# A change to a kernel

A Trainium2 kernel in raw Bass. Each change is traced through the code before it is run; then its result is given, and at the end why.

## The inputs

From the reference program:

~~~python
kernel_name = 'mk_adaln_d1_jaxref_r4_5ee368'
~~~

The reference program's inputs, by name, type and shape:

~~~text
L0_attn_x: float32 [4, 512, 512]
L0_attn_wq: float32 [512, 3072]
L0_attn_wkv_a: float32 [512, 192]
L0_attn_wkv_b: float32 [128, 4096]
L0_attn_wo: float32 [2048, 512]
L0_ffn_wa: float32 [512, 16]
L0_ffn_rg: float32 [16, 512, 256]
L0_ffn_rgb: float32 [16, 256]
L0_ffn_rw1: float32 [16, 512, 256]
L0_ffn_rb1: float32 [16, 256]
L0_ffn_rw2: float32 [16, 256, 512]
L0_ffn_rb2: float32 [16, 512]
L0_ffn_sg: float32 [2, 512, 256]
L0_ffn_sgb: float32 [2, 256]
L0_ffn_sw1: float32 [2, 512, 256]
L0_ffn_sb1: float32 [2, 256]
L0_ffn_sw2: float32 [2, 256, 512]
L0_ffn_sb2: float32 [2, 512]
L0_c: float32 [4, 512]
L0_wmod: float32 [512, 3072]
~~~

## The kernel

This version passes the check below. Parts that the changes do not touch are left out, as marked.

~~~python
from contextlib import ExitStack
import numpy as np
import concourse.bass as bass
from concourse import mybir
ALU = mybir.AluOpType
ACT = mybir.ActivationFunctionType
AX = mybir.AxisListType
F32 = mybir.dt.float32
F32R = mybir.dt.float32r
BF16 = mybir.dt.bfloat16
I32 = mybir.dt.int32
U32 = mybir.dt.uint32
B, S, D = 4, 512, 512
H, NOPE, ROPE, VD, LORA = 16, 128, 64, 128, 128
E, SH, F = 16, 2, 256
P = 128
DC = D // P
FC = F // P
TB = S // P
NT = B * TB
# ... lines 21 to 26 stand in the diff
PB = P
NBLK = (B * S * TOP - E) // PB + E
NE = E + SH
VECS = 6
class Chain:
    def __init__(self, eng, sem, base=0):
        self.eng, self.sem, self.base, self.n = eng, sem, base, 0
# ... lines 34 to 39 left out
class Kernel:
    def __init__(self, nc, ctx, ins, out):
# ... lines 42 to 47 left out
        self.hT_d = d("hT_d", [B, P, DC, 2, S], F32)
        self.cT_d = d("cT_d", [B, P, 2, S], F32)
        self.kpe_d = d("kpe_d", [B, P, 2, S], F32)
        self.c_d = d("c_d", [B, P, TB, 2, P], F32)
        self.qpe_d = d("qpe_d", [B, H * HALF // P, P, P // HALF, S], F32)
        self.mhl_d = d("mhl_d", [H // 2, P, 2, 2, D], F32)
        self.w1s_d = d("w1s_d", [NE, P, DC, 2, 2 * F], F32)
        self.w2s_d = d("w2s_d", [NE, P, FC, 2, D], F32)
# ... lines 56 to 58 left out
        self.h2_d = d("h2_d", [B * S, D], F32)
        self.h2T_d = d("h2T_d", [P, DC, 2, S], F32)
        self.y_d = d("y_d", [NBLK * PB, D], F32)
        self.ident = self.sb("ident", [P, P], F32)
    def sb(self, name, shape, dt, ctx=None):
        return (ctx or self.ctx).enter_context(self.nc.sbuf_tensor(name, shape, dt))
    def ps(self, name, shape, dt, ctx):
        return ctx.enter_context(self.nc.psum_tensor(name, shape, dt))
    def sem(self, name):
        self.sems.append(self.nc.alloc_semaphore(name=name))
        return self.sems[-1]
# ... lines 70 to 73 left out
def split3(nc, out, pairs):
    last = None
    for n, (sh, sl, mh, ml) in enumerate(pairs):
# ... lines 77 to 80 left out
class Front:
    def __init__(self, K, ctx):
        sb = lambda n, s, d: K.sb(n, s, d, ctx)
# ... lines 84 to 96 left out
    def stats(self, nc, dve, b, x, seen):
# ... lines 98 to 103 left out
        dve.sem_inc(self.step_v, 1)
# ... lines 105 to 131 left out
        self.K = K
# ... lines 133 to 158 left out
        sb = lambda n, s, d: K.sb(n, s, d, ctx)
# ... lines 160 to 170 left out
def stage_front(K, N, X, A, W, modcol):
# ... lines 172 to 184 left out
    with ExitStack() as ctx:
        sb = lambda n, s, d: K.sb(n, s, d, ctx)
# ... lines 187 to 206 left out
        px, pc = K.banks[:, 0], K.banks[:, 1]
# ... lines 208 to 212 left out
        h_hi, h_full, h_lo = K.sem("p_h_hi"), K.sem("p_h_full"), K.sem("p_h_lo")
# ... lines 214 to 231 left out
        def sync(sp, late):
# ... lines 233 to 252 left out
            def store_h(b):
                sp.wait_ge(h_hi, b * DC + DC)
                sp.wait_ge(h_lo, b * DC + DC)
# ... lines 256 to 331 left out
        def gpsimd(pool):
# ... lines 333 to 336 left out
            def q_low(b, g):
                pool.wait_ge(q_hi, b * NG + g + 1)
                nc.gpsimd.tensor_tensor(qs[:, g % 2, 1::2], qr[:, g % 2], qs[:, g % 2, 0::2].bitcast(F32),
                                        ALU.subtract).then_inc(q_lo, 1)
# ... lines 341 to 343 left out
            nc.gpsimd.memset(X.mask[:, 0:S - P], 0.0).then_inc(mask_z, 1)
            pool.wait_ge(mask_in, 16)
            nc.gpsimd.tensor_copy(X.mask[:, S - P:S], maskf).then_inc(mask_z, 1)
# ... lines 347 to 356 left out
        def scalar(act):
            def h_high(b, c):
                v = b % 2
                act.wait_ge(x_t, b * DC + c + 1)
                if c == 0:
                    act.wait_ge(mc_ok, b + 1)
                act.wait_ge(out_h[v], b // 2 * 16 + 16)
                nc.scalar.activation(hT[v][:, c, 0], px[:, c % 2], ACT.Identity, bias=mc[:, v, 0, c:c + 1],
                                     scale=mc[:, v, 1, c:c + 1]).then_inc(h_hi, 1)
            def q_high(b, g):
                act.wait_ge(rot, b * NG + g + 2)
                act.wait_ge(out_q[g % 2], (b * 2 + g // 2) * 16 + 16)
                nc.scalar.activation(qs[:, g % 2, 0::2], qr[:, g % 2], ACT.Copy).then_inc(q_hi, 1)
            def take(h):
                act.wait_ge(tr, h + 1)
                nc.scalar.activation(W.wqT[:, :], pw, ACT.Copy).then_inc(ev, 1)
                nc.scalar.activation(W.kvT[:, :], pm[:, 0:KVD], ACT.Copy).then_inc(ev, 1)
            def high(h):
# ... lines 375 to 378 left out
                nc.scalar.activation(W.hl[:, u, 0], pw, ACT.Copy).then_inc(s_hi, 1)
                nc.scalar.activation(W.ml[:, u, 0], pm, ACT.Copy).then_inc(s_hi, 1)
            def latents(b):
# ... lines 382 to 384 left out
                nc.scalar.activation(ck(b, 0)[:, 0], pc[:, 0], ACT.Copy).then_inc(c_hi, 1)
            def rope_key(b):
                act.wait_ge(k_rot, b + 1)
                nc.scalar.activation(ck(b, 1)[:, 0], kr, ACT.Copy).then_inc(k_hi, 1)
            def turned(b):
# ... lines 390 to 392 left out
                nc.scalar.activation(cr(b)[:, :, 0], pc[:, 0].rearrange("p (t n) -> p t n", t=TB), ACT.Copy).then_inc(r_hi, 1)
            for u in range(2):
                act.sem_inc(out_h[u], 16)
                act.sem_inc(out_q[u], 16)
            act.sem_inc(out_k, KST)
            act.sem_inc(out_c, 16)
# ... lines 399 to 401 left out
            nc.scalar.activation(wc[:, :, 0, 0:P], wcst[:, :, 0:LORA], ACT.Copy).then_inc(w_hi, 1)
            for e in range(2):
                part = wcst[:, :, LORA + e:NC:2]
                for i in range(2):
                    o = P + (e * 2 + i) * HALF
                    nc.scalar.activation(wc[:, :, 0, o:o + HALF], part, ACT.Copy).then_inc(w_hi, 1)
# ... lines 408 to 414 left out
            for c in range(DC):
                for e in range(2):
                    nc.scalar.activation(wpe[:, c, 0, :, e].rearrange("p g (h r) -> p g h r", r=HALF),
                                         wst[:, c, e::2].rearrange("p (g h r) -> p g h r", h=GH, r=HALF),
                                         ACT.Copy).then_inc(w_hi, 1)
# ... lines 420 to 439 left out
        def last_query(act):
            act.wait_ge(rot, B * NG + 1)
            act.wait_ge(out_q[1], B * NG // 2 * 16)
            nc.scalar.activation(qs[:, 1, 0::2], qr[:, 1], ACT.Copy).then_inc(q_hi, 1)
        def vector(dve):
# ... lines 445 to 452 left out
            def h_whole_low(b, c):
                v = b % 2
                dve.wait_ge(h_hi, b * DC + c + 1)
# ... lines 456 to 458 left out
                nc.vector.tensor_tensor(hT[v][:, c, 1], hf[:, c % 2], hT[v][:, c, 0].bitcast(F32), ALU.subtract).then_inc(h_lo, 1)
            def low(h):
                u = h % 2
                dve.wait_ge(s_hi, 2 * h + 1)
                nc.vector.tensor_tensor(W.hl[:, u, 1], pw, W.hl[:, u, 0].bitcast(F32), ALU.subtract).then_inc(s_lo, 1)
                dve.wait_ge(s_hi, 2 * h + 2)
                nc.vector.tensor_tensor(W.ml[:, u, 1], pm, W.ml[:, u, 0].bitcast(F32), ALU.subtract).then_inc(s_lo, 1)
            def mod_row(v):
# ... lines 467 to 476 left out
                dve.sem_inc(mod_ok, 1)
            def latents(b):
                dve.wait_ge(c_hi, b + 1)
                nc.vector.tensor_tensor(ck(b, 0)[:, 1], pc[:, 0], ck(b, 0)[:, 0].bitcast(F32), ALU.subtract).then_inc(c_lo, 1)
# ... lines 481 to 488 left out
            def rope_key_low(b):
                dve.wait_ge(k_hi, b + 1)
                nc.vector.tensor_tensor(ck(b, 1)[:, 1], kr, ck(b, 1)[:, 0].bitcast(F32), ALU.subtract).then_inc(k_lo, 1)
            def turned(b):
                dve.wait_ge(r_hi, b + 1)
                nc.vector.tensor_tensor(cr(b)[:, :, 1], pc[:, 0].rearrange("p (t n) -> p t n", t=TB),
                                        cr(b)[:, :, 0].bitcast(F32), ALU.subtract).then_inc(r_lo, 1)
# ... lines 496 to 502 left out
            dve.sem_inc(q_rd, 2)
            for credit in (r_lo, k_rd, rot):
                dve.sem_inc(credit, 1)
# ... lines 506 to 514 left out
            nc.vector.tensor_tensor(wc[:, :, 1, 0:P], wcst[:, :, 0:LORA], wc[:, :, 0, 0:P].bitcast(F32), ALU.subtract).then_inc(w_lo, 1)
            for e in range(2):
                part = wcst[:, :, LORA + e:NC:2]
                for i in range(2):
                    o = P + (e * 2 + i) * HALF
                    nc.vector.tensor_tensor(wc[:, :, 1, o:o + HALF], part, wc[:, :, 0, o:o + HALF].bitcast(F32),
                                            ALU.subtract).then_inc(w_lo, 1)
# ... lines 522 to 531 left out
            for c in range(DC):
                for e in range(2):
                    dve.wait_ge(w_hi, 5 + c * 2 + e + 1)
                    v_ = lambda s: wpe[:, c, s, :, e].rearrange("p g (h r) -> p g h r", r=HALF)
                    nc.vector.tensor_tensor(v_(1), wst[:, c, e::2].rearrange("p (g h r) -> p g h r", h=GH, r=HALF),
                                            v_(0).bitcast(F32), ALU.subtract).then_inc(w_lo, 1)
# ... lines 538 to 562 left out
        def tensor(pe):
# ... lines 564 to 635 left out
            for b in range(FEW):
                pe.wait_ge(h_lo, b * DC + DC)
# ... lines 638 to 659 left out
            pe.wait_ge(h_lo, b * DC + DC)
# ... lines 661 to 671 left out
class SecondNorm:
    def __init__(self, K, ctx):
        self.K = K
        sb = lambda n, s, d: K.sb(n, s, d, ctx)
# ... lines 676 to 693 left out
    def prepare(self, pool):
# ... lines 695 to 700 left out
        pool.wait_ge(self.loaded, 16 * SH)
# ... lines 702 to 706 left out
        K = self.K
# ... lines 708 to 710 left out
    def steps(self, pool, b):
        K, nc, tt = self.K, self.K.nc, self.K.nc.gpsimd.tensor_tensor
# ... lines 713 to 731 left out
        for i in range(TB):
            nc.gpsimd.tensor_scalar(self.h[:, i], self.x[:, i], self.mv[:, i, 0:1], self.rs[:, i:i + 1],
                                    ALU.subtract, ALU.mult).then_inc(ch.sem, 1)
# ... lines 735 to 738 left out
        pool.dma_start(K.h2_d[b * S:(b + 1) * S].rearrange("(t p) n -> p t n", p=P), h[:, :, :]).then_inc(self.h2_out, 16)
# ... lines 740 to 742 left out
    def last_share(self, dve, i):
        if i == 0:
            dve.wait_ge(self.loaded, 16 * SH + 32 * B)
        return self.K.nc.vector.tensor_tensor(self.acc[:, i], self.acc[:, i], self.rows[:, 0], ALU.mult)
    def last_sums(self, dve, freed):
# ... lines 748 to 750 left out
        dve.sem_inc(freed, 1)
    def last_stats(self, i):
        self.K.nc.vector.bn_stats(self.st[:, i], self.x[:, i]).then_inc(self.dch, 1)
    def last_var(self, dve):
        dve.wait_ge(self.dch, 2 * TB)
        dve.sem_inc(self.step, 1)
# ... lines 757 to 763 left out
    def last_scaled(self, dve, h):
        dve.wait_ge(self.rstd_ok, 1)
        for i in range(TB):
            self.K.nc.vector.tensor_scalar(h[:, i], self.x[:, i], self.mv[:, i, 0:1], self.rs[:, i:i + 1],
                                           ALU.subtract, ALU.mult).then_inc(self.dch, 1)
    def last_modulated(self, dve, h, v, op, n, done=None):
# ... lines 770 to 772 left out
        if done is not None:
            dve.wait_ge(self.dch, (n + 2) * TB)
            dve.sem_inc(done, 1)
# ... lines 776 to 784 left out
    def stats(self, dve, n):
        nc = self.K.nc
        dve.wait_ge(self.dch, n * (2 * TB) + TB)
        dve.sem_inc(self.step, 1)
# ... lines 789 to 792 left out
def stage_attention(K, N, X, A, front, rotated, mask_z):
    nc = K.nc
    front_sync, front_gpsimd, front_scalar, front_vector, front_tensor, last_query, last_rows = front
    PAIRS = H // 2
# ... lines 797 to 799 left out
    EXTRA = SH * DC
    with ExitStack() as ctx:
        sb = lambda n, s, d: K.sb(n, s, d, ctx)
        hT, cT, kpe, cv = A.hT, A.cT, A.kpe, A.cv
        wqk, qpe, rw, w_in, q_in, raw_in = A.wqk, A.qpe, A.rw, A.w_in, A.q_in, A.raw_in
        qT = sb("a_qT", [P, 2, S], F32R)
# ... lines 806 to 812 left out
        oT = sb("a_oT", [P, 2, 2, S], F32R)
# ... lines 814 to 829 left out
        pv, o_hi, o_lo = K.sem("a_pv"), K.sem("a_o_hi"), K.sem("a_o_lo")
        ot, ac = K.sem("a_ot"), K.sem("a_ac")
        mh_in = [K.sem("a_mh_in0"), K.sem("a_mh_in1")]
        ws_out = [K.sem("a_ws_out0"), K.sem("a_ws_out1")]
        sp_hi, sp_lo = K.sem("a_sp_hi"), K.sem("a_sp_lo")
        step_d = K.sem("a_step_d")
# ... lines 836 to 842 stand in the diff
        score_low = psS[:, 0, P:2 * P]
        groups = [(psT[:, 0], slice(0, 4 * P), [(0, 0)]),
                  (psT[:, 1], slice(OFF[3], OFF[3] + 4 * P), [(3, 0), (1, P)]),
                  (psX[:, 0:2 * P], slice(OFF[2], OFF[2] + 2 * P), [(2, 0)])]
        HALF_ = [(slice(0, 2 * P), [(0, 0, 2), (1, 0, 1)]), (slice(2 * P, S), [(0, 2, 2), (1, 1, 2), (2, 0, 2), (3, 0, 1)])]
        ends = [psS[:, 2], psZ[:, :]]
        rest = [(B * PAIRS - 2, 3)] + [(B * PAIRS - 1, t) for t in range(TB)]
# ... lines 850 to 852 left out
        def run(eng, pair, norms=False):
# ... lines 854 to 858 left out
            QB = PAIRS // 2
# ... lines 860 to 882 left out
            pair(B * PAIRS - 2, 0, 4, False, 2, None)
            pair(B * PAIRS - 1, 1, 4, True, 2, None)
# ... lines 885 to 888 left out
        with nc.Block() as block:
            @block.sync
            def _(sp):
# ... lines 892 to 894 left out
                def load_m(n, v):
                    sp.dma_start(mh[:, v].rearrange("p u s n -> p (u s n)").bitcast(F32),
                                 K.mhl_d[bass.ds(n % PAIRS, 1)].rearrange("a p u s n -> (a p) (u s n)")).then_inc(mh_in[v], 16)
# ... lines 898 to 966 left out
            def _(pool):
# ... lines 968 to 997 left out
                pool.sem_inc(landed_h, 1)
                pool.wait_ge(b_in[1], 32)
                pool.sem_inc(landed, 1)
                for b in range(1, B):
# ... lines 1002 to 1008 left out
                    pool.sem_inc(landed_c, 1)
                    pool.wait_ge(ac, b * (PAIRS * TB) + TB)
                    pool.wait_ge(N.loaded, 16 * SH + 32 * b)
                    N.steps(pool, b - 1)
                    pool.dma_start(K.base_d[b - 1].rearrange("t p n -> p t n"), N.x[:, :, :]).then_inc(N.base_out, 16)
                    if b + 1 < B:
                        pool.wait_ge(h_in[(b + 1) % 2], 16 * (b // 2 + 1))
                        pool.sem_inc(landed_h, 1)
                        pool.wait_ge(b_in[(b + 1) % 2], 32 * (b // 2 + 1))
                        pool.sem_inc(landed, 1)
# ... lines 1019 to 1021 left out
                pool.dma_start(N.h[:, :, :], K.h2_d[0:S].rearrange("(t p) n -> p t n", p=P)).then_inc(K.rows_in, 16)
                pool.wait_ge(N.loaded, 16 * SH + 32 * B)
            @block.scalar
            def _(act):
                def first_low(g):
                    act.wait_ge(sc, g * 4 + 2)
                    nc.scalar.activation(pr[0], score_low, ACT.Copy).then_inc(lw, 1)
                def exps(g):
                    for i in range(TB):
                        act.wait_ge(mx, g * 4 + i + 1)
                        nc.scalar.activation(pr[i], pr[i], ACT.Exp, bias=nmax[:, i:i + 1], scale=-1.0,
                                             accum_out=rsum[:, i:i + 1]).then_inc(ex, 1)
                def shares(g):
                    act.wait_ge(rc, g + 1)
                    for i in range(TB):
                        nc.scalar.activation(pr[i], pr[i], ACT.Copy, scale=rinv[:, i:i + 1]).then_inc(nr, 1)
                def q_high(g):
                    act.wait_ge(qp, g + 1)
                    nc.scalar.activation(qT[:, 0], psX[:, :], ACT.Copy, scale=SCALE).then_inc(q_hi, 1)
                def o_high(n, half, bank=psY[:, :]):
                    act.wait_ge(pv, n * 2 + half + 1)
                    nc.scalar.activation(oT[:, :, 0, HALF_[half][0]], two_of(bank), ACT.Copy).then_inc(o_hi, 1)
                def p_high(g, u):
                    for k, (src, dst, _) in enumerate(groups):
                        act.wait_ge(pt, g * 3 + k + 1)
                        nc.scalar.activation(pT[:, u, 0, dst], src, ACT.Copy).then_inc(p_hi, 1)
                def split_high(b, i):
                    act.wait_ge(raw_in[b], (i // 2) * 48 + 48)
                    act.wait_ge(ws_out[b], (i // 2) * 32 + 32)
                    nc.scalar.activation(ws[:, b, 0], rw[:, b], ACT.Copy).then_inc(sp_hi, 1)
# ... lines 1052 to 1075 left out
                front_scalar(act)
                for b in range(2):
                    act.sem_inc(ws_out[b], 32)
                q_high(0)
                last_query(act)
# ... lines 1081 to 1086 stand in the diff
                front_vector(dve)
                for landed_ in (landed_h, landed, landed_c):
                    dve.sem_inc(landed_, 1)
                dve.sem_inc(o_lo, 1)
                dve.sem_inc(ac, TB)
                dve.wait_ge(mask_z, 2)
                def softmax(g, between):
                    for i in range(TB):
# ... lines 1095 to 1097 left out
                        dve.sem_inc(step_d, 1)
                        w = (i + 1) * P
                        rest_of = mask[:, S - w:S] if i else pr[0]
# ... lines 1101 to 1112 left out
                def q_low(g):
                    dve.wait_ge(q_hi, g + 1)
                    nc.vector.scalar_tensor_tensor(out=qT[:, 1], in0=psX[:, :], scalar=SCALE, in1=qT[:, 0].bitcast(F32),
                                                   op0=ALU.mult, op1=ALU.subtract).then_inc(q_lo, 1)
                def o_low(n, half, bank=psY[:, :]):
                    cols = HALF_[half][0]
                    dve.wait_ge(o_hi, n * 2 + half + 1)
                    nc.vector.tensor_tensor(oT[:, :, 1, cols], two_of(bank), oT[:, :, 0, cols].bitcast(F32),
                                            ALU.subtract).then_inc(o_lo, 1)
                def p_low(g, u):
                    for k, (src, dst, _) in enumerate(groups):
                        dve.wait_ge(p_hi, g * 3 + k + 1)
                        nc.vector.tensor_tensor(pT[:, u, 1, dst], src, pT[:, u, 0, dst].bitcast(F32), ALU.subtract).then_inc(p_lo, 1)
                def split_low(b, i):
                    dve.wait_ge(sp_hi, i + 1)
                    nc.vector.tensor_tensor(ws[:, b, 1], rw[:, b], ws[:, b, 0].bitcast(F32), ALU.subtract).then_inc(sp_lo, 1)
                def add_out(n, t, src=psZ[:, :]):
                    dve.wait_ge(ot, n * 4 + t + 2)
                    dve.wait_ge(N.acc_used, n // PAIRS * TB + t + 1)
# ... lines 1132 to 1165 left out
                add_out(*rest[0], ends[0])
                for half in range(2):
                    o_low(B * PAIRS - 1, half, (psY if half == 0 else psX)[:, :])
                for i, (n, t) in enumerate(rest):
                    if i == 0:
                        continue
                    add_out(n, t, ends[i % 2])
# ... lines 1173 to 1178 stand in the diff
                    pe.wait_ge(landed_h, g // H + 1)
                    pe.wait_ge(w_in[u], (g // 2) * 16 + 16)
                    pe.wait_ge(p_lo, transposed * 3 + 1)
                    h_ = lambda c, s: hT[:, bass.ds((g // H) % 2, 1), c, s].rearrange("p a n -> p (a n)")
                    split3(nc, psX[:, :], [(wqk[:, u, 0, c], wqk[:, u, 1, c], h_(c, 0), h_(c, 1))
                                           for c in range(DC)]).then_inc(qp, 1)
                def scores(g, u):
# ... lines 1186 to 1194 left out
                    nc.tensor.matmul(score[0], X.one[:, :], mask[:, S - P:S], start=False, stop=True).then_inc(sc, 1)
# ... lines 1196 to 1205 left out
                def values(n, half, bank=psY[:, :], ahead=0):
                    pe.wait_ge(landed_c, n // PAIRS + 1)
# ... lines 1208 to 1210 left out
                    elif ahead == 0:
                        pe.wait_ge(o_lo, n * 2 + 2)
                    parts = [(j, i, k, cs, ps) for j, i, k in HALF_[half][1] for cs, ps in ((0, 0), (0, 1), (1, 0))]
                    for m, (j, i, k, cs, ps) in enumerate(parts):
# ... lines 1215 to 1224 left out
                def transposes(g):
                    pe.wait_ge(nr, g * 4 + 4)
                    for k, (dst, _, parts) in enumerate(groups):
# ... lines 1228 to 1232 left out
                def output(n, v, t, dst=psZ[:, :], ahead=0):
                    pe.wait_ge(o_lo, n * 2 + 2 + t // 2)
# ... lines 1235 to 1265 left out
                def first_turned(c):
                    for t in range(TB):
                        m = nc.tensor.transpose(turned_bank[:, c, t * P:(t + 1) * P], N.h[:, t, c * P:(c + 1) * P], K.ident[:, :])
                    m.then_inc(first_t, 1)
                front_tensor(pe)
                pe.sem_inc(ot, 1)
                qproj(0, 0, 0)
                mod(0, range(DC // 2))
                pe.wait_ge(*rotated)
# ... lines 1275 to 1290 stand in the diff
    LAST = B - 1
    RS = 3
    XS = 4
    NA = 8
    NG = 8
    NS = E + E * E + NBLK + P
    NK = NBLK + 1
    NP = 13
    JL = NBLK // XS
# ... lines 1300 to 1306 stand in the diff
        got = [ring1[:, n // (NG // 2) * 2].rearrange("p c s n -> p (c s) n").bitcast(F32) for n in range(NG)]
        late = ring1[:, 1]
        gbr = sb("s_gb", [P, D], F32)
        bo = sb("s_bo", [P, RS, D], F32)
        ys, lt = bo[:, 0:2], bo[0:2 * E, 2]
        with ExitStack() as own:
            hx = sb("s_hx", [P, 2, TB, D], F32, own)
            wa = sb("s_wa", [P, DC, P], F32R, own)
        with ExitStack() as own:
            xT = sb("s_xT", [P, 2, 2, DC, PB], F32R, own)
            eT = sb("s_eT", [P, 2, 2, FC, PB], F32R, own)
            bg = sb("s_bg", [P, RS, 2 * F], F32, own)
        at = sb("s_at", [P, NA, D], F32)
        sb("s_fill", [P, D], F32)
        bst = lt[0:2 * SH, 0:F]
        waf = sb("s_waf", [P, DC, E], F32)
        bT = sb("s_bT", [P, FC, 2 * SH], F32)
# ... lines 1324 to 1350 left out
        own = flat_of(4)
# ... lines 1352 to 1360 left out
        before = small[:, E:E + E * E].rearrange("p (e f) -> p e f", f=E)
# ... lines 1362 to 1365 left out
        turns = [*range(TB, 2 * TB), *range(TB), *range(LAST * TB, NT), *range(2 * TB, LAST * TB)]
        AHEAD = 2
        place_of = {0: 0, 1: 1, LAST: 2, 2: 3}
        pg = K.banks
        po = K.ps("s_po", [P, 2, D], F32, ctx)
        px = K.ps("s_px", [P, S], F32, ctx)
        pl = K.ps("s_pl", [P, S], F32, ctx)
# ... lines 1373 to 1379 stand in the diff
        gb_in, bt_in, bt_out, c_in, b1_out = sem("gb_in"), sem("bt_in"), sem("bt_out"), sem("c_in"), sem("b1_out")
        h3_ok, acc_free, base3 = sem("h3_ok"), sem("acc_free"), sem("base3")
        share_ok = sem("share_ok")
        bias_t, bias_ok, wa_hi, wa_ok = sem("bias_t"), sem("bias_ok"), sem("wa_hi"), sem("wa_ok")
        x_t, h_hi, h_lo = sem("x_t"), sem("h_hi"), sem("h_lo")
        lg, lt_ok, lg_t, wa_zero = sem("lg"), sem("lt_ok"), sem("lg_t"), sem("wa_zero")
        gate, up, ge, y_ok, y_hi, y_lo = sem("gate"), sem("up"), sem("ge"), sem("y_ok"), sem("y_hi"), sem("y_lo")
# ... lines 1387 to 1402 left out
        spot = lambda c, b: po[:, 1] if b in (1, 2) and c % 2 else (px[:, :] if b else pgf[:, c])
# ... lines 1404 to 1417 left out
        tiles_m = {LAST: [[], [0], [1], [2, 3, 4, 5, 6, 7, 8]], 2: [[9], [10], [11], []]}
        with nc.Block() as block:
            @block.sync
            def _(sp):
                def rows(b, s):
                    sp.dma_start(hx[:, s], K.h2_d[b * S:(b + 1) * S].rearrange("(t p) n -> p t n", p=P)).then_inc(hx_in[s], 16)
# ... lines 1424 to 1443 left out
                sp.dma_start(bst[0:SH], K.ins["L0_ffn_sgb"]).then_inc(wa_in, 16)
                sp.dma_start(bst[SH:2 * SH], K.ins["L0_ffn_sb1"]).then_inc(wa_in, 16)
# ... lines 1446 to 1457 left out
                sp.wait_ge(h_lo, LAST * DC)
# ... lines 1459 to 1461 left out
                sp.dma_start(K.h2_d[LAST * S:B * S].rearrange("(t p) n -> p t n", p=P), h3[:, :, :]).then_inc(h3_out, 16)
# ... lines 1463 to 1483 left out
                sp.sem_inc(landed1, 1)
                sp.wait_ge(pre2_in[0], 32)
                sp.sem_inc(landed2, 1)
# ... lines 1487 to 1489 left out
                for e in (1, 2):
                    sp.wait_ge(pre1_in[e], PRE1)
                    sp.sem_inc(landed1, 1)
                    sp.wait_ge(pre2_in[e], 32)
                    sp.sem_inc(landed2, 1)
# ... lines 1495 to 1497 left out
                def announce(s, n):
                    sp.wait_ge(rw1_in[s], n * 32)
                    sp.sem_inc(landed1, 1)
                    sp.wait_ge(rw2_in[s], n * 32)
                    sp.sem_inc(landed2, 1)
                def expert(e, s, landing=None):
                    done = sp.value_load(lead[0:1, bass.ds(e - 2, 1)], min_val=1, max_val=NBLK)
                    sp.wait_ge(fo, done)
                    sp.sem_inc(step_p, 1)
# ... lines 1507 to 1524 left out
                sp.sem_inc(step_p, 1)
# ... lines 1526 to 1542 left out
            def _(pool):
# ... lines 1544 to 1547 left out
                pool.wait_ge(x_t, LAST * DC)
# ... lines 1549 to 1573 left out
                for i, t in enumerate(turns):
# ... lines 1575 to 1583 left out
            def _(act):
                def h_high(b, c):
                    act.wait_ge(x_t, turn(c, b) + 1)
                    nc.scalar.activation(hT[:, b, c, 0], spot(c, b), ACT.Copy).then_inc(h_hi, 1)
                def logits(b):
                    act.wait_ge(lg, b + 1)
                    src = px if b == LAST else po[:, 0]
                    nc.scalar.activation(lt[:, :], src[0:2 * E, :], ACT.Copy).then_inc(lt_ok, 1)
                def gelu(b, m):
                    n = place_of[b] * NU + m
                    act.wait_ge(gate, n + 1)
                    if m >= 2 or place_of[b] == B - 1:
# ... lines 1596 to 1610 stand in the diff
                for m in range(2):
                    h_high(1 + m, 0)
                    h_high(1 + m, 1)
                    if m == 0:
                        act.wait_ge(bias_ok, 1)
                    gelu(0, m)
                    y_high(0, m)
                    h_high(1 + m, 2)
                    h_high(1 + m, 3)
                gelu(0, 2)
                logits(0)
                h_high(LAST, 0)
                y_high(0, 2)
                logits(1)
                h_high(LAST, 1)
                gelu(0, 3)
                logits(2)
                h_high(LAST, 2)
                h_high(LAST, 3)
                y_high(0, 3)
                logits(LAST)
# ... lines 1632 to 1635 left out
                def x_high(k, u):
                    act.wait_ge(tr, k + 1)
                    nc.scalar.activation(xT[:, u % 2, 0], px[:, :].rearrange("p (c n) -> p c n", c=DC), ACT.Copy).then_inc(x_hi, 1)
# ... lines 1639 to 1641 left out
                def step(j, u):
# ... lines 1643 to 1650 left out
                    nc.scalar.activation(y2[:, u % 2], y2[:, u % 2], ACT.Gelu).then_inc(eg, 1)
                    act.wait_ge(et, k + 1)
                    nc.scalar.activation(eT[:, u % 2, 0], py.rearrange("p (f n) -> p f n", f=FC), ACT.Copy).then_inc(e_hi, 1)
                blocks(act, step)
                def scaled(i):
# ... lines 1656 to 1659 left out
                    nc.scalar.activation(at[:, i % NA], got[i % NG][:, i % (NG // 2) * TOP], ACT.Copy, scale=wt[:, 0, t:t + 1]).then_inc(a_ok, 1)
                act.wait_ge(yo_ok, NBLK)
                for m in range(NU):
                    gelu(LAST, m)
                    y_high(LAST, m)
                    for i in tiles_m[LAST][m]:
# ... lines 1666 to 1674 left out
            def _(dve):
# ... lines 1676 to 1678 left out
                ch = Chain(dve, dch)
                def h_low(b, c):
                    dve.wait_ge(h_hi, turn(c, b) + 1)
                    tt_(hT[:, b, c, 1], spot(c, b), hT[:, b, c, 0].bitcast(F32), ALU.subtract).then_inc(h_lo, 1)
                def times(b, m):
# ... lines 1684 to 1690 stand in the diff
                    tt_(yT[:, m, 1], ys[:, m % 2], yT[:, m, 0].bitcast(F32), ALU.subtract).then_inc(y_lo, 1)
                def update(b, t):
                    n = b * TB + t
                    if t == 0:
                        dve.wait_ge(bt_in, 16 * b + 16)
# ... lines 1696 to 1701 left out
                    temp = N.t[:, 2] if b else ys[:, t % 2]
                    tt_(temp, po[:, t % 2], gbr[:, :], ALU.mult).then_inc(so_ok, 1)
# ... lines 1704 to 1723 left out
                def ranked():
                    dve.wait_ge(ranks, 2)
                    for k, hot in enumerate((oh1, oh2)):
# ... lines 1727 to 1732 left out
                    dve.sem_inc(rk_ok, 1)
# ... lines 1734 to 1739 left out
                def blocks_of():
                    ch.after(tt_(prod, hots, first[:, :].unsqueeze(1).broadcast_to([P, TOP * NT, E]), ALU.mult))
                    ch.after(v.tensor_reduce(own, prod, AX.X, ALU.add))
                    ch.after(tt_(own, own, flat_of(2), ALU.add))
                    for k in range(TOP):
                        half = slice(k * NT, (k + 1) * NT)
                        tt_(takes[:, half], own[:, half].unsqueeze(2).broadcast_to([P, NT, NK]),
# ... lines 1747 to 1751 left out
                def tokens():
                    dve.wait_ge(taken, 1)
                    v.tensor_copy(token[:, :], pl[:, 0:NK]).then_inc(token_ok, 1)
                def tables():
# ... lines 1756 to 1769 left out
                    ch.after(v.scalar_tensor_tensor(out=pos[:, :, :], in0=by_tile(own), scalar=float(PB), in1=low,
                                                    op0=ALU.mult, op1=ALU.add))
                    dve.sem_inc(tab_ok, 1)
                def shares():
                    ch.after(tt_(mt[:, :], m1[:, :], m2[:, :], ALU.add))
# ... lines 1775 to 1784 stand in the diff
                dve.wait_ge(share_ok, 1)
                N.last_sums(dve, acc_free)
                dve.wait_ge(bias_t, 1)
                v.tensor_copy(bT[:, :, :], po[:, 0, 0:FC * 2 * SH].rearrange("p (f a) -> p f a", f=FC)).then_inc(bias_ok, 1)
                dve.wait_ge(bias_ok, 1)
                h_low(1, 0)
                h_low(1, 1)
# ... lines 1792 to 1795 left out
                h_low(1, 2)
                h_low(1, 3)
# ... lines 1798 to 1800 left out
                h_low(2, 0)
                h_low(2, 1)
                times(0, 1)
                y_low(0, 1)
                h_low(2, 2)
                h_low(2, 3)
# ... lines 1807 to 1811 left out
                h_low(LAST, 0)
                h_low(LAST, 1)
                h_low(LAST, 2)
                times(0, 3)
                h_low(LAST, 3)
# ... lines 1817 to 1838 left out
                def x_low(k, u):
                    dve.wait_ge(x_hi, k + 1)
                    tt_(xT[:, u % 2, 1], px[:, :].rearrange("p (c n) -> p c n", c=DC), xT[:, u % 2, 0].bitcast(F32),
                        ALU.subtract).then_inc(x_lo, 1)
# ... lines 1843 to 1845 left out
                def rows(k, j, u):
                    bias = row_of(bo, k)
# ... lines 1848 to 1850 left out
                    tt_(yo[:, u % 2], po[:, u % 2], bias, ALU.add).then_inc(yo_ok, 1)
# ... lines 1852 to 1855 left out
                def step(j, u):
# ... lines 1857 to 1859 left out
                    bias = row_of(bg, k)
                    dve.wait_ge(fo, k + 1)
                    tt_(y2[:, u % 2], pg[:, u % 2, 0, 0:F], bias[:, 0:F], ALU.add).then_inc(g_ok, 1)
                    if isinstance(k, int) and k == 1:
                        dve.wait_ge(base_ok, 2 * TB)
                    tt_(y3[:, u % 2], pg[:, u % 2, 0, F:2 * F], bias[:, F:2 * F], ALU.add).then_inc(gu_ok, 1)
# ... lines 1866 to 1873 left out
                    tt_(eT[:, u % 2, 1], py.rearrange("p (f n) -> p f n", f=FC), eT[:, u % 2, 0].bitcast(F32),
                        ALU.subtract).then_inc(e_lo, 1)
                    if isinstance(j, int) and j == 0 and u == 1:
                        shares()
                    if isinstance(j, int) and j == JL - 1:
# ... lines 1879 to 1882 left out
                        if u == TB - 1:
                            dve.sem_inc(base3, 1)
# ... lines 1885 to 1910 left out
                def finish(i):
# ... lines 1912 to 1915 left out
                    tt_(a, final[b][t], a, ALU.add).then_inc(cch, 1)
# ... lines 1917 to 1926 left out
                for m in range(NU):
                    times(LAST, m)
                    y_low(LAST, m)
# ... lines 1930 to 1932 left out
                    for i in tiles_m[LAST][m]:
# ... lines 1934 to 1950 left out
            def _(pe):
                def x_trans(b, c):
                    n = turn(c, b)
                    if n >= 6:
                        pe.wait_ge(h_lo, n if b == LAST and c else n - 1)
                    src = N.h if b in (0, LAST) else hx[:, b % 2]
# ... lines 1957 to 1959 left out
                def router(b):
                    pe.wait_ge(h_lo, turn(DC - 1, b) + 1)
                    if b:
                        pe.wait_ge(lt_ok, b)
                    dst = px[:, :] if b == LAST else po[:, 0]
# ... lines 1965 to 1968 left out
                def by_token(b):
                    pe.wait_ge(lt_ok, b + 1)
                    for t in range(TB):
                        o = (b * TB + t) * E
                        m = nc.tensor.matmul(pl[:, o:o + E], lt[:, t * P:(t + 1) * P], two[:, :], start=True, stop=True)
                    m.then_inc(lg_t, 1)
                def first_(b, m, a, done, between=None):
                    n = place_of[b] * NU + m
                    e, f = m // FC, m % FC
                    h = late if b == 2 else hT[:, b]
                    if a == 0 and n >= 2:
                        pe.wait_ge(y_ok, n - 1)
# ... lines 1981 to 1992 stand in the diff
                def second(b, t):
                    pe.wait_ge(so_ok, b * TB + t - 1)
                    q = slice(t * P, (t + 1) * P)
                    split3(nc, po[:, t % 2], [(yT[:, m, 0, q], yT[:, m, 1, q], w2[:, m // FC, m % FC, 0], w2[:, m // FC, m % FC, 1])
                                              for m in range(NU)]).then_inc(sh_o, 1)
                def part(b, t, ms, dst=None):
                    for m in ms:
                        q = slice(t * P, (t + 1) * P)
                        o, y, w = po[:, t % 2] if dst is None else dst, yT[:, m, :, q], w2[:, m // FC, m % FC]
# ... lines 2002 to 2005 left out
                def first_two(b, between=None):
                    pe.wait_ge(y_lo, b * NU + NU - 1)
                    for t in range(2):
                        if b:
                            pe.wait_ge(so_ok, b * TB + t - 1)
                        else:
                            pe.wait_ge(lt_ok, LAST)
                            for e in range(SH):
# ... lines 2014 to 2020 left out
                def closing(b):
                    n = place_of[b] * NU
                    if b == LAST:
                        pe.wait_ge(yo_ok, NBLK)
                        pe.wait_ge(e_lo, NBLK)
                    for t in range(2):
# ... lines 2027 to 2030 left out
                        part(b, t, range(NU - 1), final[b][t])
                    pe.wait_ge(y_lo, n + NU)
                    for t in range(2):
                        part(b, t, [NU - 1], final[b][t]).then_inc(sh_o, 1)
                    if b == 2:
                        pe.wait_ge(y_ok, n + NU)
                    for t in range(2, TB):
                        part(b, t, range(NU), final[b][t]).then_inc(sh_o, 1)
# ... lines 2039 to 2050 left out
                pe.sem_inc(x_t, DC)
# ... lines 2052 to 2172 left out
                pe.sem_inc(step_e, 1)
# ... lines 2174 to 2179 left out
                first_(LAST, 0, 0, gate)
                pe.wait_ge(yo_ok, NBLK - 2)
                out(NBLK - 1, (NBLK - 1) % XS, *old)
                for m in range(NU):
                    if m:
                        first_(LAST, m, 0, gate)
                    first_(LAST, m, 1, up)
                closing(LAST)
# ... lines 2188 to 2192 left out
def program(nc, ins, out):
    with ExitStack() as ctx:
        K = Kernel(nc, ctx, ins, out)
        K_N = ExitStack()
        with K_N:
            N = SecondNorm(K, K_N)
# ... lines 2199 to 2204 stand in the diff
            with ExitStack() as att:
                A = Batch(K, att, hT)
                X = Front(K, att)
                stage_attention(K, N, X, A, *stage_front(K, N, X, A, W, modcol))
            K.free_sems()
# ... lines 2210 to 2213 left out
def constants():
    inv = (np.float32(1.0) / np.float32(10000.0) ** (np.arange(HALF, dtype=np.float32) * np.float32(2.0)
                                                     / np.float32(ROPE))).astype(np.float32)
    ang = (np.arange(S, dtype=np.float32)[:, None] * inv[None, :]).astype(np.float32)
# ... lines 2218 to 2226 left out
def kernel(**inputs):
# ... lines 2228 to 2235 left out
    out = nc.dram_tensor("out_0", (B, S, D), F32, kind="ExternalOutput").ap()
# ... lines 2237 to 2239 left out
~~~

## The check

Each version is built for the chip and then run in the instruction-level simulator with its race detector on. The run must end, and the outputs must be finite and agree with the reference within bounds. A version can fail by a data race, a semaphore race, a deadlock, NaN or inf, wrong values, a read of memory that it has not written, or a refusal by the build. The simulator fills memory that was never written with NaN and refuses most reads of bytes that still belong to an earlier tile. The race detector takes semaphore waits and drains, with what follows from them, as order. Queue order serves between TensorE's matmuls and transposes, except in the row-tile case below; on another engine it does not order a compute instruction's write after an earlier compute instruction's read, whatever the distance. It also counts as data races, when nothing orders them, two engines on one PSUM bank and 32-partition quadrant, reads included; two matmuls from different row tiles of one tiling mode into one bank and quadrant; and two Pool instructions in which different Q7 cores both read or both write the same 16 partitions, the cores being counted from each operand's start partition. A wait on an engine's compute instruction covers its earlier compute instructions. Most reads of SBUF or PSUM bytes last written under another tensor's name are refused, padding included.

## Change 1, to the kernel above

~~~diff
--- before.py
+++ after.py
@@ -21,6 +21,7 @@
 QD = NOPE + ROPE
 KVD = NOPE + VD
 SCALE = 1.0 / float(np.sqrt(NOPE + ROPE))
+TURNED = (2, 3, 1, 0)
 EPS = 1e-5
 HALF = ROPE // 2
 TOP = 2
@@ -836,7 +837,7 @@
         wm_in, mod_mm, mod_ev = [K.sem("a_wm_in0"), K.sem("a_wm_in1")], K.sem("a_mod_mm"), K.sem("a_mod_ev")
         mod_ch, mod_out = K.sem("a_mod_ch"), K.sem("a_mod_out")
         spare_bank = [psY[0:B, :], psZ[0:B, :]]
-        first_t = K.sem("a_first_t")
+        first_t, first_hi, first_lo = K.sem("a_first_t"), K.sem("a_first_hi"), K.sem("a_first_lo")
         turned_bank = K.banks.rearrange("p a b n -> p (a b) n")
         N.sems("a_")
         score = [psS[:, 0, 0:P], psS[:, 0, 2 * P:4 * P], psS[:, 1, 0:3 * P], psS[:, 2, :]]
@@ -1081,6 +1082,9 @@
                 run(act, pair)
                 for half in range(2):
                     o_high(B * PAIRS - 1, half, (psY if half == 0 else psX)[:, :])
+                for k, c in enumerate(TURNED):
+                    act.wait_ge(first_t, k + 1)
+                    nc.scalar.activation(K.ring1[:, 0, c, 0], turned_bank[:, c], ACT.Copy).then_inc(first_hi, 1)
             @block.vector
             def _(dve):
                 dve.sem_inc(p_lo, 1)
@@ -1173,6 +1177,11 @@
                     if n == B * PAIRS - 1 and t < TB - 1:
                         dve.wait_ge(ac, n * 4 + t + 1 + TB)
                         N.last_share(dve, t)
+                    if i in (2, 3):
+                        k, c = i - 2, TURNED[i - 2]
+                        dve.wait_ge(first_hi, k + 1)
+                        nc.vector.tensor_tensor(K.ring1[:, 0, c, 1], turned_bank[:, c], K.ring1[:, 0, c, 0].bitcast(F32),
+                                                ALU.subtract).then_inc(first_lo, 1)
             @block.tensor
             def _(pe):
                 def qproj(g, u, transposed):
@@ -1275,16 +1284,17 @@
                 pe.wait_ge(mask_z, 3)
                 run(pe, pair)
                 for i, (n, t) in enumerate(rest):
-                    if i == len(rest) - 1:
+                    if i == 2:
                         pe.wait_ge(K.rows_in, 16)
-                        first_turned(0)
-                        first_turned(1)
+                        first_turned(TURNED[0])
+                        first_turned(TURNED[1])
+                    elif i > 2:
+                        pe.wait_ge(o_lo, 2 * B * PAIRS + i - 3)
+                        first_turned(TURNED[i - 1])
                     output(n, n % 2, t, ends[i % 2], 1)
                     if i == 0:
                         values(B * PAIRS - 1, 0, ahead=1)
                         values(B * PAIRS - 1, 1, psX[:, :], 1)
-                first_turned(2)
-                first_turned(3)
 def stage_ffn(K, N, w1):
     nc = K.nc
     NU = SH * FC
@@ -1300,7 +1310,8 @@
     with ExitStack() as ctx:
         sb = lambda n, s, d, c=ctx: K.sb(n, s, d, c)
         w2 = sb("s_w2", [P, SH, FC, 2, D], F32R)
-        ring1 = sb("s_ring1", [P, B, DC, 2, S], F32R)
+        sb("s_place1", [P, B * DC * 2 * S], F32)
+        ring1 = K.ring1
         ring2 = sb("s_ring2", [P, RS, FC, 2, D], F32R)
         hT = ring1
         yT = ring2[:, 1:RS].rearrange("p r f s n -> p (r f) s n")
@@ -1373,7 +1384,7 @@
         pr, pn = pl[:, NT * E:2 * NT * E], pl[:, 0:E]
         py = pl[:, 0:FC * PB]
         pgf = pg[:, :, :, :].rearrange("p a b n -> p (a b) n")
-        final = {LAST: [po[:, 0], po[:, 1], px[:, :], pl[:, :]], 2: [pg[:, 0, 0], pg[:, 0, 1], pg[:, 1, 0], pg[:, 1, 1]]}
+        final = {LAST: [po[:, 0], po[:, 1], px[:, :], pl[:, :]], 2: [pg[:, 1, 0], pg[:, 1, 1], pg[:, 0, 0], pg[:, 0, 1]]}
         sem = lambda n: K.sem("s_" + n)
         many = lambda n, c: [K.sem(f"s_{n}{i}") for i in range(c)]
         hx_in, sw1_in, sw2_in, wa_in = many("hx_in", 2), [K.shared_in, sem("sw1_in1")], many("sw2_in", SH), sem("wa_in")
@@ -1596,15 +1607,14 @@
                         act.wait_ge(y_lo, n - 1)
                     elif b:
                         act.wait_ge(base_ok, place_of[b] * TB - 1 + m)
-                    nc.scalar.activation(ys[:, m % 2], pg[:, m % 2, 0], ACT.Gelu, bias=bT[:, m % FC, m // FC:m // FC + 1]).then_inc(ge, 1)
+                    nc.scalar.activation(ys[:, m % 2], pg[:, 1 - m % 2, 0], ACT.Gelu, bias=bT[:, m % FC, m // FC:m // FC + 1]).then_inc(ge, 1)
                 def y_high(b, m):
                     act.wait_ge(y_ok, place_of[b] * NU + m + 1)
                     nc.scalar.activation(yT[:, m, 0], ys[:, m % 2], ACT.Copy).then_inc(y_hi, 1)
                 def affinity():
                     act.wait_ge(lg_t, B)
                     nc.scalar.activation(af, pl[:, 0:NT * E].rearrange("p (t e) -> p t e", e=E), ACT.Sigmoid).then_inc(sig, 1)
-                for c in range(DC):
-                    h_high(0, c)
+                act.sem_inc(h_hi, DC)
                 act.wait_ge(wa_in, 48)
                 act.wait_ge(wa_zero, 1)
                 nc.scalar.activation(wa[:, :, 0:E], waf[:, :, :], ACT.Copy).then_inc(wa_hi, 1)
@@ -1684,7 +1694,7 @@
                     n = place_of[b] * NU + m
                     dve.wait_ge(up, n + 1)
                     dve.wait_ge(ge, n + 1)
-                    v.scalar_tensor_tensor(out=ys[:, m % 2], in0=pg[:, m % 2, 1], scalar=bT[:, m % FC, SH + m // FC:SH + m // FC + 1],
+                    v.scalar_tensor_tensor(out=ys[:, m % 2], in0=pg[:, 1 - m % 2, 1], scalar=bT[:, m % FC, SH + m // FC:SH + m // FC + 1],
                                            in1=ys[:, m % 2], op0=ALU.add, op1=ALU.mult).then_inc(y_ok, 1)
                 def y_low(b, m):
                     dve.wait_ge(y_hi, place_of[b] * NU + m + 1)
@@ -1775,10 +1785,11 @@
                     ch.after(v.reciprocal(mt[:, :], mt[:, :]))
                     ch.after(tt_(wt[:, 0], m1[:, :], mt[:, :], ALU.mult))
                     ch.after(tt_(wt[:, 1], m2[:, :], mt[:, :], ALU.mult))
+                dve.sem_inc(h_lo, 2)
+                for c in TURNED[2:]:
+                    h_low(0, c)
                 v.memset(wa[:, :, 2 * E:P].bitcast(U32), 0).then_inc(wa_zero, 1)
                 tt_(two[:, :], K.ident[0:2 * E, 0:E], K.ident[0:2 * E, E:2 * E], ALU.add)
-                for c in range(DC):
-                    h_low(0, c)
                 dve.wait_ge(wa_hi, 1)
                 tt_(wa[:, :, E:2 * E], waf[:, :, :], wa[:, :, 0:E].bitcast(F32), ALU.subtract).then_inc(wa_ok, 1)
                 N.last_share(dve, TB - 1).then_inc(share_ok, 1)
@@ -1981,12 +1992,12 @@
                     if b == 0:
                         pe.wait_ge(sw1_in[e], 16)
                     o = slice(a * F + f * P, a * F + (f + 1) * P)
-                    for c in range(DC):
+                    for q, c in enumerate(TURNED if b == 0 else range(DC)):
                         if b == 0 and m == 0 and a == 0:
-                            pe.wait_ge(h_lo, c + 1)
-                        nc.tensor.matmul(pg[:, m % 2, a], w1[:, e, c, 0, o], h[:, c, 0], start=c == 0, stop=False)
-                        nc.tensor.matmul(pg[:, m % 2, a], w1[:, e, c, 0, o], h[:, c, 1], start=False, stop=False)
-                        r = nc.tensor.matmul(pg[:, m % 2, a], w1[:, e, c, 1, o], h[:, c, 0], start=False, stop=c == DC - 1)
+                            pe.wait_ge(h_lo, q + 1)
+                        nc.tensor.matmul(pg[:, 1 - m % 2, a], w1[:, e, c, 0, o], h[:, c, 0], start=q == 0, stop=False)
+                        nc.tensor.matmul(pg[:, 1 - m % 2, a], w1[:, e, c, 0, o], h[:, c, 1], start=False, stop=False)
+                        r = nc.tensor.matmul(pg[:, 1 - m % 2, a], w1[:, e, c, 1, o], h[:, c, 0], start=False, stop=q == DC - 1)
                         if between is not None:
                             between(c)
                     r.then_inc(done, 1)
@@ -2199,6 +2210,9 @@
             with ExitStack() as own:
                 W = Weights(K, own)
             hT = K.sb("a_hT", [P, 2, DC, 2, S], F32R, K_N)
+            with ExitStack() as own:
+                K.sb("x_below", [P, SH * FC * 2 * D], F32, own)
+                K.ring1 = K.sb("s_ring1", [P, B, DC, 2, S], F32R, own)
             K.banks = K.ps("x_banks", [P, 2, 2, S], F32, K_N)[:, :, :, :]
             K.rows_in, K.shared_in = nc.alloc_semaphore(name="x_rows_in"), nc.alloc_semaphore(name="x_shared_in")
             modcol = N.b2[:, 0:B * 2 * DC].rearrange("p (b v c) -> p b v c", b=B, v=2)
~~~

### Trace

1. Hunks in order.
 - `TURNED = (2, 3, 1, 0)` is a new chunk order.
 - `first_hi`, `first_lo` are two new semaphores.
 - Scalar tail: four PSUM-to-SBUF copies from `turned_bank[:, c]` into `K.ring1[:, 0, c, 0]`.
 - Vector tail: at i = 2, 3, two subtractions into `K.ring1[:, 0, c, 1]`.
 - Tensor tail: transposes of `N.h` go to i = 2, 3, 4, with waits on `rows_in` and `o_lo`.
 - `stage_ffn`: a placeholder `s_place1`; `ring1` becomes `K.ring1`.
 - `final[2]` swaps its bank pairs; `gelu`, `times`, `first_` use `1 - m % 2`.
 - Scalar and vector starts of the FFN: `h_high(0, c)` is replaced by `sem_inc(h_hi, DC)`, and two of four `h_low(0, c)` by `sem_inc(h_lo, 2)`.
 - `program`: `x_below` and `s_ring1` are allocated after `hT` and released.

2. SBUF place. `x_below` takes SH*FC*2*D*4 = 2*2*2*512*4 = 16384 bytes per partition. `w2` takes the same 16384, and `s_place1` takes 4*4*2*512*4 = 65536, the size of `ring1`. If `stage_ffn` starts where `hT` ends (its call is left out, but it uses `N` and `K.banks`, both of `K_N`), `ring1` sits exactly under `s_place1`. Nothing printed writes under the placeholder's name, so reads stay under `s_ring1`. Peak space does not grow in the FFN.

3. Does the early write hit live attention data? `ring1[:, 0]` covers bytes 16384 to 32768 after `hT`, where `Batch` allocates. Its lines are left out. Double-buffered at the shapes of the DRAM copies, `cT` and `kpe` take 8192 each; `cv` in one buffer takes 4096, `wqk` with 2 x 2 x 4 x 128 fp32 takes 8192 and `qpe` with 2 x 512 fp32 takes 4096, filling 32768. Those are TensorE operands. The last `values` run at i = 0, the transposes at i = 2. The scalar write waits `first_t >= 1`, and a wait on TensorE's later instruction covers its earlier ones, so operands read by that engine are released. Raw weight staging is consumed by `split_high` and `split_low` in `run`, before this tail. The exact layout is unseen; no conflict can be shown.

4. PSUM in the tail. `psS` has three banks, `psT` two, `psX`, `psY`, `psZ` one each, eight in all, so four must share `K.banks`. Which ones is left out. The waits suggest banks 2, 3 under `psT`, bank 1 under `psY`, bank 0 under `psX`. Values: `o_lo` starts at 1 by `dve.sem_inc(o_lo, 1)` and gains 2 per pair, 32 pairs, ending at 65. At i = 3 the wait is 64 + 0 = 64, which means half 0 of pair 31 was read by `o_low` from `psY`. At i = 4 it is 65, half 1 from `psX`. `o_low` itself waits `o_hi`, so the scalar read of the bank is behind it too.

5. Banks 2, 3 at i = 2 have no new wait of their own. `output(31, 0)` at i = 1 has waited `o_lo >= 62 + 2 + 0 = 64`, so `values` of pair 31 half 0 has run, and half 1 is issued earlier on the same queue. Those consume `pT`, which `p_low` writes while reading `psT`. The waits in `values` are partly left out, but the operand dependency requires them. This closes for the `psT` reading of step 4.

6. Could the tail deadlock? Tensor at i = 2 needs `rows_in >= 16`, from Pool's load of `N.h`. Pool's printed waits before it reach `ac >= 3*32 + 4 = 100` and `N.loaded`, long met before pair 31. Lines 1019 to 1021 are left out; a wait there on the final outputs would be a cycle, yet nothing printed points to one. Scalar does both `o_high`, then waits `first_t` 1..4, which TensorE raises at i = 2 (twice), 3, 4. Vector does `o_low` twice, then `add_out` i = 1, 2, then waits `first_hi >= 1`. `first_t` 1 comes before output 2, so that is satisfied. At i = 3 it needs `first_hi >= 2`, also from transposes at i = 2. Output 4 reuses `ends[0]`, freed by `add_out` at i = 2, which precedes the vector wait. No cycle.

7. New operands and conflicts. Scalar copies PSUM to F32R SBUF. The vector subtraction has one PSUM input and one SBUF input, within the Trainium skill's limit of one PSUM tensor input on VectorE. Scalar reads bank 2, then signals; vector reads bank 2 after `first_hi >= 1` while scalar may be on bank 3. Vector on 3 runs while scalar may be on 1. TensorE writes 1 and 0 and never returns to 2 or 3 in this block. No bank has two engines at once.

8. Across the stages: `first_lo` has no waiter, and `h_hi`, `h_lo` are credited at once. The writes lie in the attention `nc.Block`, the readers in the FFN's. The preceding version likewise has transposes in one block and PSUM reads in the next with `pe.sem_inc(x_t, DC)` as credit and no printed wait on `first_t`; that handover depends on the block end ordering completion. The same end orders `ring1` before the FFN.

9. FFN counts. Vector credits `h_lo` 2, then `h_low(0, 1)` gives 3 and `h_low(0, 0)` gives 4. `first_(0, 0, 0)` at q = 0..3 uses c = 2, 3, 1, 0 and waits 1, 2, 3, 4: each c has its low part. `start` is at q = 0 and `stop` at q = 3, so accumulation flags follow position. `h_hi` starts at 4, so `h_low(1, 0)` still waits for the fifth. Later `x_trans` thresholds keep their totals.

10. Bank clash: m = 0 writes `pg[:, 1]`, banks 2 and 3, whose halves were finished in attention; `h_low(0, 1)` and `h_low(0, 0)` read banks 1 and 0. m = 1 writes `pg[:, 0]` only after TensorE has waited `h_lo >= 4`. The parity swap is what closes this. `gelu` and `times` read the swapped pair, and n >= 2 still waits `y_ok` n - 1.

11. `final[2]`: m = 2 is now in pair 1, m = 3 in pair 0. `closing(2)` writes t = 0, 1 first, now into pair 1, and t = 2, 3 only after `y_ok` n + 4. This matches. `first_(LAST, 0)` now enters pair 1; NBLK = 4088 // 128 + 8 = 39, and block 38 (u = 2) used pair 0, block 37 pair 1, so the entry is not into the last block's pair.

12. The other transition is block 0 in `pg[:, 0, 0]`, where m = 3 of batch 1 now lies in pair 0. If TensorE finishes batch 1's outputs first, their `y_lo` wait covers `times`, hence the bank. The order lies in lines 2052 to 2172, left out. Also `between(c)` would now run in TURNED order in a batch 0 call that passes it; its callers are left out, so nothing can be rested on either.

13. Weighing: the counts, swaps and waits fit together. The riskiest access is the early scalar write to `ring1[:, 0]`, closed by `act.wait_ge(first_t, k + 1)` behind all TensorE reads. The remaining doubt is the unseen entry into the expert blocks, which would be a PSUM race. The forecast is a pass.

Verdict before the run: it passes the check (chance of passing: 68 in 100).

### Result

The version passed the check.

## Why change 1 passed

A near version failed with a data race:

~~~text
PsumBankConflict: PSUM bank conflict (core 0): PE WRITE(x_banks) and the earlier DVE READ(x_banks) both use PSUM bank 0, partitions 0-31, and nothing orders them: the earlier instruction is DVE instruction #1337 and engine PE is only synchronized with DVE instructions through #1335.
Prior Instruction I-9686 : DVE TensorTensor wait:S[s_h_hi]>=1 out=[dt.float32r@s_ring1_set+512:[[16384, 128], [1, 512]]] in=[dt.float32@x_banks_set:[[2048, 128], [1, 512]], dt.float32@s_ring1_set:[[16384, 128], [1, 512]]] op=AluOpType.subtract  update:S[s_h_lo]++1
[cut]
~~~

From that version to this one:

~~~diff
--- before.py
+++ after.py
@@ -1385,5 +1385,5 @@
         py = pl[:, 0:FC * PB]
         pgf = pg[:, :, :, :].rearrange("p a b n -> p (a b) n")
-        final = {LAST: [po[:, 0], po[:, 1], px[:, :], pl[:, :]], 2: [pg[:, 0, 0], pg[:, 0, 1], pg[:, 1, 0], pg[:, 1, 1]]}
+        final = {LAST: [po[:, 0], po[:, 1], px[:, :], pl[:, :]], 2: [pg[:, 1, 0], pg[:, 1, 1], pg[:, 0, 0], pg[:, 0, 1]]}
         sem = lambda n: K.sem("s_" + n)
         many = lambda n, c: [K.sem(f"s_{n}{i}") for i in range(c)]
@@ -1608,5 +1608,5 @@
                     elif b:
                         act.wait_ge(base_ok, place_of[b] * TB - 1 + m)
-                    nc.scalar.activation(ys[:, m % 2], pg[:, m % 2, 0], ACT.Gelu, bias=bT[:, m % FC, m // FC:m // FC + 1]).then_inc(ge, 1)
+                    nc.scalar.activation(ys[:, m % 2], pg[:, 1 - m % 2, 0], ACT.Gelu, bias=bT[:, m % FC, m // FC:m // FC + 1]).then_inc(ge, 1)
                 def y_high(b, m):
                     act.wait_ge(y_ok, place_of[b] * NU + m + 1)
@@ -1695,5 +1695,5 @@
                     dve.wait_ge(up, n + 1)
                     dve.wait_ge(ge, n + 1)
-                    v.scalar_tensor_tensor(out=ys[:, m % 2], in0=pg[:, m % 2, 1], scalar=bT[:, m % FC, SH + m // FC:SH + m // FC + 1],
+                    v.scalar_tensor_tensor(out=ys[:, m % 2], in0=pg[:, 1 - m % 2, 1], scalar=bT[:, m % FC, SH + m // FC:SH + m // FC + 1],
                                            in1=ys[:, m % 2], op0=ALU.add, op1=ALU.mult).then_inc(y_ok, 1)
                 def y_low(b, m):
@@ -1996,7 +1996,7 @@
                         if b == 0 and m == 0 and a == 0:
                             pe.wait_ge(h_lo, q + 1)
-                        nc.tensor.matmul(pg[:, m % 2, a], w1[:, e, c, 0, o], h[:, c, 0], start=q == 0, stop=False)
-                        nc.tensor.matmul(pg[:, m % 2, a], w1[:, e, c, 0, o], h[:, c, 1], start=False, stop=False)
-                        r = nc.tensor.matmul(pg[:, m % 2, a], w1[:, e, c, 1, o], h[:, c, 0], start=False, stop=q == DC - 1)
+                        nc.tensor.matmul(pg[:, 1 - m % 2, a], w1[:, e, c, 0, o], h[:, c, 0], start=q == 0, stop=False)
+                        nc.tensor.matmul(pg[:, 1 - m % 2, a], w1[:, e, c, 0, o], h[:, c, 1], start=False, stop=False)
+                        r = nc.tensor.matmul(pg[:, 1 - m % 2, a], w1[:, e, c, 1, o], h[:, c, 0], start=False, stop=q == DC - 1)
                         if between is not None:
                             between(c)
~~~

The easiest place to break is the FFN's first gate matmul. Vector now credits `dve.sem_inc(h_lo, 2)` before any FFN `h_low`, so TensorE's waits for q = 0 and 1, `pe.wait_ge(h_lo, q + 1)`, can be met while vector has yet to read chunks 1 and 0 in PSUM banks 1 and 0.

With `pg[:, 1 - m % 2, a]` the m = 0 gate goes to bank 2 and its up part to bank 3. Those hold chunks 2 and 3, which scalar and vector finished at the end of attention. Within the first gate, q = 2 and q = 3 wait for `h_lo` 3 and 4, so both remaining reads are over before any later `first_` call writes pair 0. `gelu` and `times` read the same swapped pair, and `final` for batch 2 is swapped to match.

The near version wrote `pg[:, m % 2, a]`, so its first gate went to bank 0 after `h_lo` 1. The message names PE WRITE(x_banks) against I-9686: its input is at offset 0 of `x_banks`, its output at element 512 of `s_ring1`, its wait `s_h_hi` 1. That is `h_low(0, 0)`. The PE instruction is not named; the first gate matmul is likely. The rule, one PSUM bank and quadrant used by two engines with nothing ordering them, comes from the check and the message; the Trainium skill makes it a hardware error as well.

The trace in hindsight. The forecast was right. Step 10 decided it, with the counts of step 9: m = 0 in banks 2 and 3, and "The parity swap is what closes this".

Step 13 is false in "behind all TensorE reads": `first_t` reaches 1 before the outputs for i = 2, 3 and 4, which still read on TensorE. It covers only what was issued earlier, the last `values` among them. It also ranks that SBUF write as riskiest, while the near version failed in PSUM.

Step 11 miscounts NBLK: `E` is 16, so it is 4080 // 128 + 16 = 47, not 39. The last blocks are 46 (u = 2, pair 0) and 45 (pair 1), so its parities still hold.

Steps 3, 4 and 5 rested on inferred layouts, step 8 on the block end, steps 11 and 12 on unprinted block order. The pass settles these doubts for this simulator run, among them Pool's omitted waits in step 6.

To carry over. When semaphore credits replace reads moved to an earlier stage, check that the first PSUM writes those credits release go to banks whose reads are already finished, and that every reader of a swapped bank pair is swapped too.
